# A change to a kernel

A Trainium2 kernel in raw Bass. Each change is traced through the code before it is run; then its result is given, and at the end why.

## The inputs

From the reference program:

~~~python
kernel_name = 'mk_vit_tower_postln_d1_tok_img1024_r4_4dbc27'
~~~

The reference program's inputs, by name, type and shape:

~~~text
x: float32 [8, 3, 256, 256]
L0_tok_scharr: float32 [2, 1, 3, 3]
L0_attn_Wq: float32 [256, 256]
L0_attn_bq: float32 [256]
L0_attn_Wk: float32 [256, 256]
L0_attn_bk: float32 [256]
L0_attn_Wv: float32 [256, 256]
L0_attn_bv: float32 [256]
L0_ffn_Wr: float32 [256, 8]
L0_ffn_W1: float32 [8, 256, 1024]
L0_ffn_W2: float32 [8, 1024, 256]
~~~

## The kernel

This version passes the check below. Parts that the changes do not touch are left out, as marked.

~~~python
from contextlib import ExitStack
import numpy as np
import concourse.bass as bass
from concourse import mybir
P = 128
ALU = mybir.AluOpType
ACT = mybir.ActivationFunctionType
AX_X = mybir.AxisListType.X
F32 = mybir.dt.float32
F32R = mybir.dt.float32r
BF16 = mybir.dt.bfloat16
U32 = mybir.dt.uint32
GRAY = (0.2989, 0.587, 0.114)
EPS = 1e-5
MASKED = -3.0e38
CAP_FACTOR = 1.25
NOWHERE = 1 << 20
def vit_tower_kernel(
    nc: bass.Bass,
    x: bass.AP,
    scharr: bass.AP,
    Wq: bass.AP,
# ... lines 23 to 31 left out
):
    B, CH, S, D = x.shape
    E, _, F = W1.shape
    DC, SC, FC = D // P, S // P, F // P
    T = B * S
    CAP = int(CAP_FACTOR * T / E)
    TAPS = 3
    REACH = P + 2
    SPAN = P + 4
    PAD_COLS = D + TAPS - 1
    ROW = D + 2
    SLOTS = [(i, min(P, CAP - i)) for i in range(0, CAP, P)]
    NS = len(SLOTS)
    SCALE = float(D) ** -0.5
    assert D == 2 * P and S == 2 * P and CH == 3 and F % P == 0
    dispatched = nc.dram_tensor("dispatched", [E * CAP, ROW], F32, kind="Internal").ap()
    out_rows = out.rearrange("b s d -> (b s) d")
    with ExitStack() as ctx:
        def sb(name, shape, dt=F32):
            return ctx.enter_context(nc.sbuf_tensor(name, shape, dt))
        def sem(name):
            return ctx.enter_context(nc.semaphore(name))
        bank = [ctx.enter_context(nc.psum_tensor(f"bank{i}", [P, 512], F32)) for i in range(8)]
        BIAS_OUT = 64
# ... lines 56 to 59 left out
        TAP_COLS = 2 * TAPS * TAPS
# ... lines 61 to 65 left out
        minus_half = sb("minus_half", [P, 4])
# ... lines 67 to 78 left out
        VG, XG, VCOLS = D, D + E, D + 2 * E + 2
        side = sb("side", [P, DC, VCOLS - D])
        const_gate = sb("const_gate", [P, E])
        WCOLS = DC * F + FC * D
        PIECE = WCOLS // 4
# ... lines 84 to 88 left out
        def halves(start, *dims):
            n = int(np.prod(dims))
            names = "abc"[:len(dims)]
            cut = f"p ({' '.join(names)}) -> p {' '.join(names)}"
            sizes = dict(zip(names, dims))
            return [t[:, start:start + n].rearrange(cut, **sizes) for t in (attn_hi, attn_lo)]
# ... lines 95 to 98 left out
        GRAY_AT = 3 * DC * S + DC * (D + VCOLS)
# ... lines 100 to 102 left out
        BAND = TAPS * 2 * SPAN
# ... lines 104 to 106 left out
        PIX, MASK, EIN = 2 * CH * SC * D, TAPS * SPAN, E * NS * ROW
# ... lines 108 to 112 left out
        red = sb("red", [P, 2, SC, D])
        tokens_mem = sb("tokens_mem", [P, max(12 * D, 4 * NS * D)])
        edges_abs = tokens_mem[:, 0:4 * D].rearrange("p (c f s) -> p c f s", c=DC, f=2)
        xT = sb("xT", [P, 2, DC, S])
# ... lines 117 to 139 left out
        TR = 3
# ... lines 141 to 156 left out
        slot = sb("slot", [P, TR, SC], U32)
        ein = images[:, 0:EIN].rearrange("p (e j r) -> p e j r", e=E, j=NS)
        einT_hi = sb("einT_hi", [P, 2, DC, CAP], F32R)
        einT_lo = sb("einT_lo", [P, 2, DC, CAP], F32R)
        def hidden_halves(n):
            if n >= FC * (E - 1) + 2:
                c = slice((n % FC) * CAP, (n % FC + 1) * CAP)
                return w_hi[:, E % 2, c], w_lo[:, E % 2, c]
            return h_hi[:, n % 3, :], h_lo[:, n % 3, :]
        h_hi = sb("h_hi", [P, 3, CAP], F32R)
        h_lo = sb("h_lo", [P, 3, CAP], F32R)
        sums = sb("sums", [P, DC, CAP])
        slot_index = tokens_mem[:, 8 * D:8 * D + CAP]
        placed = sb("placed", [P, SC])
        def pick(b, s):
            return sums[:, s, :] if b == B - 1 else tokens_mem[:, s * CAP:(s + 1) * CAP]
        SUM_BANKS, TURNED, LAST_BANKS = (4, 5), ((2, 0), (2, D), (6, 0)), (3, 7, 4)
        y = tokens_mem[:, 0:2 * NS * D].rearrange("p (b j d) -> p b j d", b=2, j=NS)
        ystats = sb("ystats", [P, NS, 6])
        ymv = sb("ymv", [P, NS, 2])
        yve = sb("yve", [P, NS])
        ynmean = sb("ynmean", [P, NS])
        yrstd = sb("yrstd", [P, 2, NS])
        ynmr = sb("ynmr", [P, 2, NS])
        z = tokens_mem[:, 2 * NS * D:4 * NS * D].rearrange("p (b j d) -> p b j d", b=2, j=NS)
        taps_in = sem("taps_in")
        wr_in = sem("wr_in")
        mean_done = sem("mean_done")
        pick_ready = sem("pick_ready")
        early_turned = sem("early_turned")
        blue_ready = sem("blue_ready")
        warm_ready = sem("warm_ready")
        wr_centred = sem("wr_centred")
        gate_in_ready = sem("gate_in_ready")
        tallied = sem("tallied")
        row_ready = sem("row_ready")
        taps_spread = sem("taps_spread")
        scaled_ready = sem("scaled_ready")
        part_ready = sem("part_ready")
        bias_in = sem("bias_in")
        consts_in = sem("consts_in")
        attn_w_in = sem("attn_w_in")
        wv_in = sem("wv_in")
        still_ready = sem("still_ready")
        w_in = [sem(f"w_in{i}") for i in range(2)]
        pix_in = [sem(f"pix_in{i}") for i in range(2)]
        first_pix = sem("first_pix")
        blanked = sem("blanked")
        rows_out = [sem(f"rows_out{i}") for i in range(TR)]
        lone_out = [sem(f"lone_out{i}") for i in range(2)]
        ein_in = [sem(f"ein_in{i}") for i in range(E)]
        z_out = [sem(f"z_out{i}") for i in range(2)]
        pool_const = sem("pool_const")
        pool_step = sem("pool_step")
# ... lines 211 to 267 left out
        yrstd_ready = sem("yrstd_ready")
        z_ready = sem("z_ready")
        block = ctx.enter_context(nc.Block())
        dispatched_w = dispatched.rearrange("(k p) r -> p k r", p=P)
        BLANKS = 4
        KB = E * CAP // P // BLANKS
        L = B - 1
        @block.sync
        def _(sp):
            def load_picture(b):
                if b >= 2:
                    sp.wait_ge(gray_ready, b - 1)
                sp.dma_start(pix[:, b % 2].rearrange("p c s d -> p (c s) d"),
                             x[b].rearrange("c (s p) d -> p (c s) d", p=P)).then_inc(pix_in[b % 2], 16)
            def load_first(e):
                if e >= 2:
                    sp.wait_ge(w_lo_ready, 4 * (e - 1))
                sp.dma_start(w_raw[:, e % 2, 0:DC * F].rearrange("p (c f) -> p c f", c=DC),
                             W1[e].rearrange("(c p) f -> p c f", p=P)).then_inc(w_in[e % 2], 16)
            def load_second(e):
                sp.dma_start(w_raw[:, e % 2, DC * F:WCOLS].rearrange("p (c d) -> p c d", c=FC),
                             W2[e].rearrange("(c p) d -> p c d", p=P)).then_inc(w_in[e % 2], 16)
            def store_lone(b):
                sp.wait_ge(lone_ready, b + 1)
                sp.dma_start(out_rows[b * S:(b + 1) * S].rearrange("(s p) d -> p s d", p=P), lone[:, b % 2]
                             ).then_inc(lone_out[b % 2], 16)
            def load_rows(e):
                full = CAP // P
                sp.dma_start(ein[:, e, 0:full, :],
                             dispatched[e * CAP:e * CAP + full * P].rearrange("(j p) r -> p j r", p=P)
                             ).then_inc(ein_in[e], 16)
                sp.dma_start(ein[0:CAP - full * P, e, full, :],
                             dispatched[e * CAP + full * P:(e + 1) * CAP]).then_inc(ein_in[e], 16)
            def fill_table(k):
                sp.dma_start(dispatched_w[:, k * KB:(k + 1) * KB, :],
                             blank[:, :].unsqueeze(1).broadcast_to([P, KB, ROW])).then_inc(blanked, 16)
# ... lines 304 to 340 left out
            for i in range(2):
                sp.wait_ge(lone_out[i], 16 * (B // 2))
                sp.wait_ge(z_out[i], 16 * NS * (E // 2))
        @block.gpsimd
        def _(pool):
            steps = [0]
            def step(ins):
                steps[0] += 1
                ins.then_inc(pool_step, 1)
            def settle():
                pool.wait_ge(pool_step, steps[0])
            def link(ins):
                step(ins)
                settle()
# ... lines 355 to 384 left out
            settle()
            pool.memset(minus_half[:, 0:4], -0.5).then_inc(pool_const, 1)
            def scale_rows(b):
                pool.wait_ge(var_ready, b + 1)
                if b >= 2:
                    pool.wait_ge(t_ready, SC * (b - 1))
                    pool.wait_ge(lexp_ready, b - 1)
                link(pool.tensor_tensor(rstd[:, b % 2], ve[:, :], minus_half[:, 0:SC], ALU.pow))
                pool.tensor_tensor(nmr[:, b % 2], nmean[:, :], rstd[:, b % 2], ALU.mult).then_inc(rstd_ready, 1)
            def number_rows(b):
                if b >= TR:
                    pool.wait_ge(rows_out[b % TR], 16 * SC * (b // TR))
                step(pool.tensor_copy(trow[:, b % TR, :, D + 1:D + 2].bitcast(U32),
                                      token_id[:, SC * b:SC * b + SC].unsqueeze(2)))
            def scale_lone(b):
                link(pool.tensor_tensor(v2[:, :], rstd[:, b % 2], rstd[:, b % 2], ALU.mult))
                link(pool.tensor_tensor(v2n[:, :], v2[:, :], mv[:, :, 1], ALU.mult))
                link(pool.tensor_scalar(v2e[:, :], v2n[:, :], 1.0, EPS / 4, ALU.mult, ALU.add))
                if b >= 2:
                    pool.wait_ge(lone_ready, b - 1)
                pool.tensor_tensor(lone_scale[:, b % 2], v2e[:, :], minus_half[:, 0:SC], ALU.pow
                                   ).then_inc(lone_scale_ready, 1)
            def gate_tokens(b):
                pool.wait_ge(rowc_ready, b + 1)
                if b >= 2:
                    pool.wait_ge(onehot_ready, b - 1)
                pool.tensor_tensor(gate_in[:, b % 2], val[:, b % 2, :, XG:XG + E],
                                   const_gate[:, :].unsqueeze(1).broadcast_to([P, SC, E]), ALU.add
                                   ).then_inc(gate_in_ready, 1)
            def tally(b):
                pool.wait_ge(onehot_ready, b + 1)
                if b >= 1:
                    pool.wait_ge(tallied, b)
                link(pool.tensor_tensor(onehots[:, b + 1, :], onehots[:, b, :], onehot[:, b % 2, 0, :], ALU.add))
                pool.tensor_tensor(onehots[:, b + 1, :], onehots[:, b + 1, :], onehot[:, b % 2, 1, :], ALU.add
                                   ).then_inc(tallied, 1)
            def scatter(b):
                pool.wait_ge(slot_ready, b + 1)
                pool.wait_ge(factor_ready, b + 1)
                settle()
                if b == 0:
                    pool.wait_ge(blanked, 16 * BLANKS)
                if b == L - 1:
                    pool.wait_ge(ein_in[0], 32)
                for s in range(SC):
                    pool.indirect_dma_start(
                        dispatched, bass.IndirectOffsetOnAxis(ap=slot[:, b % TR, s:s + 1], axis=0),
                        trow[:, b % TR, s, :], None, bounds_check=E * CAP - 1, oob_is_err=False
                    ).then_inc(rows_out[b % TR], 16)
            def add_blue(b):
                pool.wait_ge(blue_ready, b - 1)
                pool.wait_ge(warm_ready, b - 1)
                pool.tensor_tensor(red[:, b % 2], red[:, b % 2], pix[:, b % 2, 2], ALU.add).then_inc(gray_ready, 1)
# ... lines 438 to 455 left out
            def scale_out(e):
                pool.wait_ge(yvar_ready, e + 1)
                if e >= 2:
                    pool.wait_ge(z_ready, e - 1)
                link(pool.tensor_tensor(yrstd[:, e % 2], yve[:, :], minus_half[:, 0:NS], ALU.pow))
                pool.tensor_tensor(ynmr[:, e % 2], ynmean[:, :], yrstd[:, e % 2], ALU.mult).then_inc(yrstd_ready, 1)
            def scatter_tile(e, j):
                n = SLOTS[j][1]
                pool.indirect_dma_start(
                    out_rows, bass.IndirectOffsetOnAxis(ap=ein[0:n, e, j, D + 1:D + 2].bitcast(U32), axis=0),
                    z[0:n, e % 2, j, :], None, bounds_check=T - 1, oob_is_err=False
                ).then_inc(z_out[e % 2], 16)
            def scatter_out(e):
                if e == 0:
                    for i in range(2):
                        pool.wait_ge(lone_out[i], 16 * (B // 2))
                pool.wait_ge(z_ready, e + 1)
                for j in range(NS):
                    scatter_tile(e, j)
            for e in range(E - 1):
                scale_out(e)
                if e < E - 2:
                    scatter_out(e)
            def scale_last(j):
                e, c = E - 1, slice(j, j + 1)
                pool.wait_ge(yvar_ready, E + j)
                link(pool.tensor_tensor(yrstd[:, e % 2, c], yve[:, c], minus_half[:, c], ALU.pow))
                pool.tensor_tensor(ynmr[:, e % 2, c], ynmean[:, c], yrstd[:, e % 2, c], ALU.mult
                                   ).then_inc(yrstd_ready, 1)
            scale_last(0)
            scatter_out(E - 2)
            for j in range(NS):
                if j + 1 < NS:
                    scale_last(j + 1)
                pool.wait_ge(z_ready, E + j)
                scatter_tile(E - 1, j)
        @block.scalar
        def _(act):
            def scale_blue(b):
                act.wait_ge(pix_in[b % 2], 16 * (b // 2 + 1))
                act.activation(pix[:, b % 2, 2], pix[:, b % 2, 2], ACT.Copy, scale=GRAY[2] / GRAY[0]
                               ).then_inc(blue_ready, 1)
            def gray_high(b):
                act.wait_ge(gray_ready, b + 1)
                if b >= 2:
                    act.wait_ge(conv_done, DC * (b - 1))
                act.activation(gray_hi[:, b % 2, :, 1:D + 1], red[:, b % 2], ACT.Copy).then_inc(gray_hi_ready, 1)
            def band_high():
                act.wait_ge(band_ready, 2)
                act.activation(band_hi[:, :, :, :], band[:, :, :, :], ACT.Copy).then_inc(band_hi_ready, 1)
            def edges(b, c):
                if b >= 1:
                    act.wait_ge(xT_ready, b)
                act.wait_ge(conv_done, DC * b + c + 1)
                act.activation(edges_abs[:, c].rearrange("p f s -> p (f s)"), bank[c][:, :], ACT.Abs
                               ).then_inc(edges_ready, 1)
            def tokens_high(b):
                act.wait_ge(xT_ready, b + 1)
                if b >= 2:
                    act.wait_ge(scores_done, b - 1)
                act.activation(xT_hi[:, b % 2], xT[:, b % 2], ACT.Copy).then_inc(xT_hi_ready, 1)
            def project_keys(b):
                act.wait_ge(y_done, b + 1)
                if b >= 1:
                    act.wait_ge(scores_done, b)
                for c in range(DC):
                    ins = act.activation(yT_hi[:, c, :], bank[3][:, c * S:(c + 1) * S], ACT.Identity,
                                         bias=key_bias[:, c:c + 1])
                ins.then_inc(yT_hi_ready, 1)
            def project_values(b):
                act.wait_ge(v_done, b + 1)
                if b >= 2:
                    act.wait_ge(attn_done, b - 1)
                    act.wait_ge(gate_in_ready, b - 1)
                for s in range(SC):
                    act.activation(val[:, b % 2, s, :], bank[s][:, 0:VCOLS - 2], ACT.Copy)
            def row_constant(b):
                if b >= 1:
                    act.wait_ge(nbias_ready, SC * b)
                for s in range(SC):
                    ins = act.activation(rowc[:, s:s + 1], bank[s][:, VCOLS - 2:VCOLS - 1], ACT.Identity,
                                         bias=bias_dot[:, 0:1], scale=SCALE)
                ins.then_inc(rowc_ready, 1)
            def probs(b):
                if b >= 1:
                    act.wait_ge(pT_done, b)
                for s in range(SC):
                    n = (s + 1) * P
                    act.wait_ge(nbias_ready, SC * b + s + 1)
                    ins = act.activation(prob[:, s, 0:n], score[:, s, 0:n], ACT.Exp, bias=nbias[:, s:s + 1],
                                         scale=-1.0, accum_out=psumr[:, b % 2, s:s + 1])
                ins.then_inc(probs_ready, 1)
            def prob_t(b):
                act.wait_ge(pT_done, b + 1)
                if b >= 1:
                    act.wait_ge(attn_done, b)
                act.activation(probT[:, :], bank[7][:, 0:S + P], ACT.Copy).then_inc(probT_ready, 1)
            def norm_rows(b):
                act.wait_ge(rstd_ready, b + 1)
                if b >= TR:
                    act.wait_ge(rows_out[b % TR], 16 * SC * (b // TR))
                for s in range(SC):
                    act.activation(trow[:, b % TR, s, 0:D], resid[:, b % 2, s, :], ACT.Identity,
                                   bias=nmr[:, b % 2, s:s + 1], scale=rstd[:, b % 2, s:s + 1]).then_inc(t_ready, 1)
            def norm_lone(b):
                act.wait_ge(lone_scale_ready, b + 1)
                act.wait_ge(t_ready, SC * (b + 1))
                if b >= 2:
                    act.wait_ge(lone_out[b % 2], 16 * (b // 2))
                for s in range(SC):
                    ins = act.activation(lone[:, b % 2, s, :], trow[:, b % TR, s, 0:D], ACT.Copy,
                                         scale=lone_scale[:, b % 2, s:s + 1])
                ins.then_inc(lone_ready, 1)
            def route_exp(b):
                act.wait_ge(lsub_ready, b + 1)
                if b >= 1:
                    act.wait_ge(factor_ready, b)
                for s in range(SC):
                    ins = act.activation(lexp[:, s, :], lsub[:, s, :], ACT.Exp, scale=rstd[:, b % 2, s:s + 1],
                                         accum_out=lsum[:, s:s + 1])
                ins.then_inc(lexp_ready, 1)
            def split_high(n):
                e, k = divmod(n, 4)
                c = slice(k * PIECE, (k + 1) * PIECE)
                act.wait_ge(w_in[e % 2], 32 * (e // 2 + 1))
                if e >= 2:
                    act.wait_ge(h_used, FC * (e - 1))
                act.activation(w_hi[:, e % 2, c], w_raw[:, e % 2, c], ACT.Copy).then_inc(w_hi_ready, 1)
# ... lines 584 to 588 left out
            for dx in range(TAPS):
                for f in range(2):
                    tap = f * TAPS * TAPS + dx
                    ins = act.activation(band[:, dx, f, :], tap_mask[:, 0], ACT.Copy, scale=half_taps[:, tap:tap + 1])
                ins.then_inc(part_ready, 1)
            band_high()
# ... lines 595 to 604 left out
            for i in range(B):
# ... lines 606 to 610 left out
                if i + 2 < B:
                    scale_blue(i + 2)
                else:
                    split_high(i + 2 - B)
                if i >= 2:
# ... lines 616 to 633 left out
            def ein_t(e):
                if e >= 2:
                    act.wait_ge(h_done, FC * (e - 1))
                for c, b in enumerate((3, 7) if e else (0, 1)):
                    act.wait_ge(einT_done, DC * e + c + 1)
                    act.activation(einT_hi[:, e % 2, c, :], bank[b][:, 0:CAP], ACT.Copy).then_inc(einT_hi_ready, 1)
            def hidden(e, j):
                n = FC * e + j
                act.wait_ge(h_done, n + 1)
                if n >= 3:
                    act.wait_ge(h_used, min(n - 2, FC * (E - 1)))
                act.activation(hidden_halves(n)[0], bank[n % 2][:, 0:CAP], ACT.Relu).then_inc(h_hi_ready, 1)
            def store_sums(e):
                if e >= 1:
                    act.wait_ge(turned, e)
                for c in range(DC):
                    if c < DC - 1:
                        act.wait_ge(chunk_done, (DC - 1) * e + c + 1)
                    else:
                        act.wait_ge(h_used, FC * (e + 1))
                    act.activation(sums[:, c, :], bank[SUM_BANKS[c]][:, 0:CAP], ACT.Copy).then_inc(sum_ready, 1)
            def norm_out(e):
                act.wait_ge(yrstd_ready, e + 1)
                if e >= 2:
                    act.wait_ge(z_out[e % 2], 16 * NS * (e // 2))
                for j, (_, n) in enumerate(SLOTS):
                    ins = act.activation(z[0:n, e % 2, j, :], y[0:n, e % 2, j, :], ACT.Identity,
                                         bias=ynmr[0:n, e % 2, j:j + 1], scale=yrstd[0:n, e % 2, j:j + 1])
                ins.then_inc(z_ready, 1)
            ein_t(0)
            for e in range(E):
                for j in range(FC):
                    hidden(e, j)
                    if j == 0:
                        split_high(4 * e + 3)
                    if e >= 1 and j == 1:
                        store_sums(e - 1)
                    if e >= 2 and j == 2:
                        norm_out(e - 2)
                    if e == E - 1 and j == 7:
                        norm_out(e - 1)
                    if e + 1 < E:
                        if j in (3, 4, 7):
                            split_high(4 * (e + 1) + (3, 4, 7).index(j))
                        if j == 5:
                            ein_t(e + 1)
            e = E - 1
            act.wait_ge(z_out[e % 2], 16 * NS * (e // 2))
            for j, (_, n) in enumerate(SLOTS):
                act.wait_ge(yrstd_ready, E + j)
                act.activation(z[0:n, e % 2, j, :], y[0:n, e % 2, j, :], ACT.Identity,
                               bias=ynmr[0:n, e % 2, j:j + 1], scale=yrstd[0:n, e % 2, j:j + 1]
                               ).then_inc(z_ready, 1)
        @block.vector
        def _(dve):
            steps = [0]
            def step(ins):
                steps[0] += 1
                ins.then_inc(dve_step, 1)
            def settle():
                dve.wait_ge(dve_step, steps[0])
            def link(ins):
                step(ins)
                settle()
            def make_gray(b):
                dve.wait_ge(pix_in[b % 2], 16 * (b // 2 + 1))
                link(dve.scalar_tensor_tensor(red[:, b % 2], pix[:, b % 2, 1], GRAY[1] / GRAY[0], pix[:, b % 2, 0],
                                              ALU.mult, ALU.add))
                dve.scalar_tensor_tensor(red[:, b % 2], pix[:, b % 2, 2], GRAY[2] / GRAY[0], red[:, b % 2],
                                         ALU.mult, ALU.add).then_inc(gray_ready, 1)
            def red_and_green(b):
                dve.wait_ge(pix_in[b % 2], 16 * (b // 2 + 1))
                dve.scalar_tensor_tensor(red[:, b % 2], pix[:, b % 2, 1], GRAY[1] / GRAY[0], pix[:, b % 2, 0],
                                         ALU.mult, ALU.add).then_inc(warm_ready, 1)
            def gray_low(b):
                dve.wait_ge(gray_hi_ready, b + 1)
                dve.tensor_tensor(gray_lo[:, b % 2, :, 1:D + 1], red[:, b % 2],
                                  gray_hi[:, b % 2, :, 1:D + 1].bitcast(F32), ALU.subtract).then_inc(gray_lo_ready, 1)
            def make_band(dx):
                dve.wait_ge(part_ready, dx + 1)
                for dy in range(1, TAPS):
                    for f in range(2):
                        tap = (f * TAPS + dy) * TAPS + dx
                        ins = dve.scalar_tensor_tensor(band[:, dx, f, :], tap_mask[:, dy], half_taps[:, tap:tap + 1],
                                                       band[:, dx, f, :], ALU.mult, ALU.add)
                        if dx < TAPS - 1 or dy < TAPS - 1:
                            step(ins)
                        else:
                            ins.then_inc(band_ready, 1)
                    if dy < TAPS - 1:
                        settle()
            dve.memset(one_row[:, :], 1.0).then_inc(row_ready, 1)
            dve.memset(xT_hi[:, 0].bitcast(F32), 1.0).then_inc(still_ready, 1)
            dve.wait_ge(taps_spread, 1)
            dve.tensor_scalar(half_taps[:, :], bank[4][:, 0:TAP_COLS], 0.5 * GRAY[0], None, ALU.mult).then_inc(scaled_ready, 1)
            dve.wait_ge(mask_ready, TAPS)
            dve.wait_ge(scaled_ready, 1)
# ... lines 731 to 733 left out
            dve.wait_ge(first_pix, 16)
            link(dve.scalar_tensor_tensor(red[:, 0, 0], pix[:, 0, 1, 0], GRAY[1] / GRAY[0], pix[:, 0, 0, 0],
                                          ALU.mult, ALU.add))
            step(dve.scalar_tensor_tensor(red[:, 0, 0], pix[:, 0, 2, 0], GRAY[2] / GRAY[0], red[:, 0, 0],
                                          ALU.mult, ALU.add))
            dve.wait_ge(pix_in[0], 16)
            link(dve.scalar_tensor_tensor(red[:, 0, 1], pix[:, 0, 1, 1], GRAY[1] / GRAY[0], pix[:, 0, 0, 1],
                                          ALU.mult, ALU.add))
            dve.scalar_tensor_tensor(red[:, 0, 1], pix[:, 0, 2, 1], GRAY[2] / GRAY[0], red[:, 0, 1],
                                     ALU.mult, ALU.add).then_inc(gray_ready, 1)
            gray_low(0)
            dve.wait_ge(band_hi_ready, 1)
            dve.tensor_tensor(band_lo[:, :, :, :], band[:, :, :, :], band_hi[:, :, :, :].bitcast(F32), ALU.subtract
                              ).then_inc(band_lo_ready, 1)
            def tokens(b):
                dve.wait_ge(edges_ready, DC * (b + 1))
                if b >= 2:
                    dve.wait_ge(scores_done, b - 1)
                dve.tensor_tensor(xT[:, b % 2], edges_abs[:, :, 0, :], edges_abs[:, :, 1, :], ALU.add
                                  ).then_inc(xT_ready, 1)
            def tokens_low(b):
                dve.wait_ge(xT_hi_ready, b + 1)
                dve.tensor_tensor(xT_lo[:, b % 2], xT[:, b % 2], xT_hi[:, b % 2].bitcast(F32), ALU.subtract
                                  ).then_inc(xT_lo_ready, 1)
            def split_low(n):
                e, k = divmod(n, 4)
                c = slice(k * PIECE, (k + 1) * PIECE)
                dve.wait_ge(w_hi_ready, n + 1)
                dve.tensor_tensor(w_lo[:, e % 2, c], w_raw[:, e % 2, c], w_hi[:, e % 2, c].bitcast(F32),
                                  ALU.subtract).then_inc(w_lo_ready, 1)
            def residual_in(b, s):
                if s == 0:
                    dve.wait_ge(xnat_done, b + 1)
                if b == 0 and s == 0:
                    dve.wait_ge(consts_in, 48)
                ins = dve.tensor_tensor(xb[:, b % 2, s, :], bank[2][:, s * D:(s + 1) * D], bvb[:, :], ALU.add)
                step(ins) if s < SC - 1 else ins.then_inc(xb_ready, 1)
            def keys_low(b):
                dve.wait_ge(yT_hi_ready, b + 1)
                for c in range(DC):
                    ins = dve.scalar_tensor_tensor(yT_lo[:, c, :], bank[3][:, c * S:(c + 1) * S],
                                                   key_bias[:, c:c + 1], yT_hi[:, c, :].bitcast(F32),
                                                   ALU.add, ALU.subtract)
                    if c < DC - 1:
                        step(ins)
                ins.then_inc(yT_ready, 1)
            def softmax_max(b):
# ... lines 781 to 789 left out
                for s in range(SC):
                    dve.wait_ge(nmax_ready, SC * b + s + 1)
                    dve.tensor_scalar(nbias[:, s:s + 1], nmax[:, s:s + 1], rowc[:, s:s + 1], rowc[:, s:s + 1],
                                      ALU.subtract, ALU.add).then_inc(nbias_ready, 1)
            def softmax_sum(b):
                dve.wait_ge(probs_ready, b + 1)
                step(dve.reciprocal(rinv[:, b % 2, :], psumr[:, b % 2, :]))
            def residual(b):
                dve.wait_ge(attn_done, b + 1)
                settle()
                dve.wait_ge(xb_ready, b + 1)
                if b >= 2:
                    dve.wait_ge(t_ready, SC * (b - 1))
                for s, at in enumerate((7, 5)):
                    dve.scalar_tensor_tensor(resid[:, b % 2, s, :], bank[at][:, 0:D],
                                             rinv[:, b % 2, s:s + 1], xb[:, b % 2, s, :], ALU.mult, ALU.add
                                             ).then_inc(resid_ready, 1)
            def moments(b):
                for s in range(SC):
                    dve.wait_ge(resid_ready, SC * b + s + 1)
                    step(dve.bn_stats(stats[:, s, :], resid[:, b % 2, s, :]))
                if b >= 1:
                    dve.wait_ge(lone_scale_ready, b)
                settle()
                for s in range(SC):
                    step(dve.bn_aggr(mv[:, s, :], stats[:, s, :]))
                settle()
                step(dve.tensor_scalar(nmean[:, :], mv[:, :, 0], -1.0, None, ALU.mult))
                dve.tensor_scalar(ve[:, :], mv[:, :, 1], EPS, None, ALU.add).then_inc(var_ready, 1)
            def route(b):
                dve.wait_ge(attn_done, b + 1)
# ... lines 821 to 829 left out
                if b >= 1:
                    dve.wait_ge(lexp_ready, b)
                dve.tensor_tensor(lsub[:, :, :], gate[:, :, :], peak, ALU.subtract).then_inc(lsub_ready, 1)
                settle()
                link(dve.tensor_tensor(hrank[:, :, :], hit[:, :, :], rank[:, :, :], ALU.mult))
# ... lines 835 to 840 left out
            def factor(b):
                dve.wait_ge(lexp_ready, b + 1)
                dve.reciprocal(trow[:, b % TR, :, D], lsum[:, :]).then_inc(factor_ready, 1)
# ... lines 844 to 891 left out
            dve.tensor_tensor(wvT_lo[:, :, D:VCOLS], side[:, :, :], wvT_hi[:, :, D:VCOLS].bitcast(F32),
                              ALU.subtract).then_inc(setup_ev, 1)
            dve.wait_ge(pool_const, 3)
            for i in range(B):
# ... lines 896 to 926 left out
            def ein_t(e):
                for c, b in enumerate((3, 7) if e else (0, 1)):
                    dve.wait_ge(einT_hi_ready, DC * e + c + 1)
                    ins = dve.tensor_tensor(einT_lo[:, e % 2, c, :], bank[b][:, 0:CAP],
                                            einT_hi[:, e % 2, c, :].bitcast(F32), ALU.subtract)
                    ins.then_inc(einT_ready, 1)
            def hidden(e, j):
                n = FC * e + j
                dve.wait_ge(h_hi_ready, n + 1)
                hi, lo = hidden_halves(n)
                dve.scalar_tensor_tensor(lo, bank[n % 2][:, 0:CAP], 0.0, hi.bitcast(F32), ALU.max, ALU.subtract
                                         ).then_inc(h_ready, 1)
            def expert_out(e):
                if e >= 2:
                    dve.wait_ge(z_ready, e - 1)
                dve.wait_ge(turned, e + 1)
                if e == 0:
                    dve.wait_ge(ein_in[0], 64)
                for j, (_, n) in enumerate(SLOTS):
                    at, o = TURNED[j]
                    dve.scalar_tensor_tensor(y[0:n, e % 2, j, :], bank[at][0:n, o:o + D],
                                             ein[0:n, e, j, D:D + 1], ein[0:n, e, j, 0:D],
                                             ALU.mult, ALU.add).then_inc(y_ready, 1)
            def expert_stats(e):
                for j, (_, n) in enumerate(SLOTS):
                    dve.wait_ge(y_ready, NS * e + j + 1)
                    step(dve.bn_stats(ystats[0:n, j, :], y[0:n, e % 2, j, :]))
            def expert_var(e):
                if e >= 1:
                    dve.wait_ge(yrstd_ready, e)
                settle()
                for j, (_, n) in enumerate(SLOTS):
                    step(dve.bn_aggr(ymv[0:n, j, :], ystats[0:n, j, :]))
                settle()
                step(dve.tensor_scalar(ynmean[:, :], ymv[:, :, 0], -1.0, None, ALU.mult))
                settle()
                dve.tensor_scalar(yve[:, :], ymv[:, :, 1], EPS, None, ALU.add).then_inc(yvar_ready, 1)
            ein_t(0)
            for e in range(E):
                for j in range(FC):
                    hidden(e, j)
                    if j in (0, 1):
                        split_low(4 * e + 2 + j)
                    if e >= 1:
                        if j == 3:
                            expert_out(e - 1)
                        if j == (7 if e < E - 1 else 4):
                            expert_stats(e - 1)
                        if j == (7 if e < E - 1 else 5):
                            expert_var(e - 1)
                    if e + 1 < E:
                        if j in (4, 6):
                            split_low(4 * (e + 1) + (j - 4) // 2)
                        if j == 5:
                            ein_t(e + 1)
            e = E - 1
            dve.wait_ge(yrstd_ready, e)
            for j, (_, n) in enumerate(SLOTS):
                dve.wait_ge(last_done, j + 1)
                dve.scalar_tensor_tensor(y[0:n, e % 2, j, :], bank[LAST_BANKS[j]][0:n, 0:D],
                                         ein[0:n, e, j, D:D + 1], ein[0:n, e, j, 0:D],
                                         ALU.mult, ALU.add).then_inc(y_ready, 1)
                dve.wait_ge(y_ready, NS * e + j + 1)
                link(dve.bn_stats(ystats[0:n, j, :], y[0:n, e % 2, j, :]))
                link(dve.bn_aggr(ymv[0:n, j, :], ystats[0:n, j, :]))
                step(dve.tensor_scalar(ynmean[:, j:j + 1], ymv[:, j, 0:1], -1.0, None, ALU.mult))
                dve.tensor_scalar(yve[:, j:j + 1], ymv[:, j, 1:2], EPS, None, ALU.add).then_inc(yvar_ready, 1)
                settle()
        @block.tensor
        def _(pe):
            def product(to, a, b, first, last):
                (ah, al), (bh, bl) = a, b
                pe.matmul(to, ah, bh, start=first, stop=False)
                pe.matmul(to, ah, bl, start=False, stop=False)
                return pe.matmul(to, al, bh, start=False, stop=last)
            def setup_keys():
                pe.wait_ge(attn_w_in, 16 * 2)
                for c in range(DC):
                    for k in range(DC):
                        ins = pe.matmul(bank[3][:, c * D:(c + 1) * D], wq[:, k, c * P:(c + 1) * P],
                                        wk[:, k, :], start=(k == 0), stop=(k == DC - 1))
                ins.then_inc(setup_mm, 1)
            def setup_biases():
                pe.wait_ge(bias_in, 16 * 2)
                pe.wait_ge(scaled_ready, 1)
                for c in range(DC):
                    for k in range(DC):
                        pe.matmul(bank[4][:, c:c + 1], wk[:, k, c * P:(c + 1) * P], bqc[:, k:k + 1],
                                  start=(k == 0), stop=(k == DC - 1))
                for c in range(DC):
                    for k in range(DC):
                        pe.matmul(bank[4][:, DC + c:DC + c + 1], wq[:, k, c * P:(c + 1) * P], bkc[:, k:k + 1],
# ... lines 1019 to 1023 left out
            def setup_values():
                pe.wait_ge(pool_const, 1)
                pe.wait_ge(wv_in, 16)
                for c in range(DC):
                    for k in range(DC):
                        ins = pe.transpose(bank[2][:, c * D + k * P:c * D + (k + 1) * P],
                                           wv[:, k, c * P:(c + 1) * P], ident[:, :])
                ins.then_inc(setup_mm, 1)
                pe.wait_ge(wr_in, 16)
                for k in range(DC):
                    ins = pe.matmul(bank[5][:, 0:E], avg[:, :], wr[:, k, :], start=(k == 0), stop=(k == DC - 1))
                ins.then_inc(mean_done, 1)
# ... lines 1036 to 1048 left out
            def convolve(b, c, terms=range(3)):
# ... lines 1050 to 1055 left out
                for t in terms:
# ... lines 1057 to 1059 left out
                    for dx in range(TAPS):
                        if b == 0 and c == 0 and dx == 0 and t != 1:
                            pe.wait_ge(band_hi_ready if t == 0 else band_lo_ready, 1)
                        for s in range(SC):
                            first, last = t == dx == s == 0, t == dx == TAPS - 1 and s == SC - 1
# ... lines 1065 to 1070 left out
            def project_keys(b):
                pe.wait_ge(xT_hi_ready, b + 1)
                if b >= 1:
                    pe.wait_ge(yT_ready, b)
                for t, (half, of_x) in enumerate(((wqk_hi, xT_hi), (wqk_lo, xT_hi), (wqk_hi, xT_lo))):
                    if t == 2:
                        pe.wait_ge(xT_lo_ready, b + 1)
# ... lines 1078 to 1083 left out
            def tokens_as_rows(b):
                pe.wait_ge(xT_ready, b + 1)
                if b >= 1:
                    pe.wait_ge(xb_ready, b)
                for s in range(SC):
                    for c in range(DC):
                        ins = pe.transpose(bank[2][:, s * D + c * P:s * D + (c + 1) * P],
                                           xT[:, b % 2, c, s * P:(s + 1) * P], ident[:, :])
                ins.then_inc(xnat_done, 1)
            def project_values(b):
                if b == 0:
                    pe.wait_ge(setup_ev, 2)
                pe.wait_ge(edges_ready, DC * (b + 1))
                for s in range(SC):
                    t = slice(s * P, (s + 1) * P)
                    for k in range(DC):
                        ins = product(bank[s][:, 0:VCOLS], (xT_hi[:, b % 2, k, t], xT_lo[:, b % 2, k, t]),
                                      (wvT_hi[:, k, :], wvT_lo[:, k, :]), k == 0, k == DC - 1)
                ins.then_inc(v_done, 1)
# ... lines 1103 to 1116 left out
            def prob_t(b):
                pe.wait_ge(probs_ready, b + 1)
                if b >= 1:
                    pe.wait_ge(resid_ready, SC * b)
                    pe.wait_ge(onehot_ready, b)
                pe.transpose(bank[7][:, 0:P], prob[:, 0, 0:P], ident[:, :])
                pe.transpose(bank[7][:, P:2 * P], prob[:, 1, 0:P], ident[:, :])
                pe.transpose(bank[7][:, 2 * P:3 * P], prob[:, 1, P:2 * P], ident[:, :]).then_inc(pT_done, 1)
            def attend(b):
                pe.wait_ge(probT_ready, b + 1)
                pe.matmul(bank[7][:, 0:XG], probT[:, 0:P], val[:, b % 2, 0, 0:XG], start=True, stop=True)
                pe.matmul(bank[5][:, 0:XG], probT[:, P:2 * P], val[:, b % 2, 0, 0:XG], start=True, stop=False)
                pe.matmul(bank[5][:, 0:XG], probT[:, 2 * P:3 * P], val[:, b % 2, 1, 0:XG], start=False, stop=True
                          ).then_inc(attn_done, 1)
            def count(b):
                pe.wait_ge(onehot_ready, b + 1)
                if b >= 1:
                    pe.wait_ge(tallied, b)
                    pe.wait_ge(slot_ready, b)
                o, acc = 0, bank[4]
                pe.matmul(acc[:, o:o + E], ones[:, :], onehots[:, b, :], start=True, stop=False)
                pe.matmul(acc[:, o:o + E], tri[:, :], onehot[:, b % 2, 0, :], start=False, stop=True)
                pe.matmul(acc[:, o + E:o + 2 * E], ones[:, :], onehots[:, b, :], start=True, stop=False)
                pe.matmul(acc[:, o + E:o + 2 * E], ones[:, :], onehot[:, b % 2, 0, :], start=False, stop=False)
                pe.matmul(acc[:, o + E:o + 2 * E], tri[:, :], onehot[:, b % 2, 1, :], start=False, stop=True
                          ).then_inc(count_done, 1)
            def keep_warm(n):
                for _ in range(n):
                    pe.matmul(bank[3][:, :], xT_hi[:, 0, 0, 0:P], xT_hi[:, 0].rearrange("p c s -> p (c s)"),
                              start=True, stop=True)
# ... lines 1147 to 1175 left out
            def place(b):
                if b == L - 1:
                    pe.wait_ge(rowc_ready, B)
                for c in range(DC):
                    for s in range(SC):
                        pe.wait_ge(pick_ready, SC * (b - L + 1) + s + 1)
                        pe.wait_ge(t_ready, SC * b + s + 1)
                        ins = pe.matmul(bank[c][:, 0:CAP], trow[:, b % TR, s, c * P:(c + 1) * P], pick(b, s),
                                        start=(b == L - 1 and s == 0), stop=(b == L and s == SC - 1),
                                        skip_group_check=True)
                    if b == L:
                        ins.then_inc(einT_done, 1)
            def early_turn():
                pe.wait_ge(ein_in[0], 32)
                for c in range(DC):
                    for j, (o, n) in enumerate(SLOTS):
                        ins = pe.matmul(bank[c][:, o:o + n], ein[0:n, 0, j, c * P:(c + 1) * P], ident[0:n, 0:n],
                                        start=False, stop=False, skip_group_check=True)
                ins.then_inc(early_turned, 1)
# ... lines 1195 to 1198 left out
            def ein_t(e):
                pe.wait_ge(ein_in[e], 32)
                pe.wait_ge(einT_ready, DC * e)
                for c, b in enumerate((3, 7)):
                    for j, (o, n) in enumerate(SLOTS):
                        ins = pe.transpose(bank[b][:, o:o + n], ein[0:n, e, j, c * P:(c + 1) * P],
                                           ident[0:n, 0:n])
                    ins.then_inc(einT_done, 1)
# ... lines 1207 to 1219 left out
            def wait_hidden(e, j):
                pe.wait_ge(h_ready, FC * e + j + 1)
                if j % 4 == 0:
                    pe.wait_ge(w_lo_ready, 4 * e + 3 + j // 4)
            def halves_of_hidden(n, cols):
                return [half[:, cols] for half in hidden_halves(n)]
            def halves_of_second(e, first, end):
                return w_hi[:, e % 2, first:end], w_lo[:, e % 2, first:end]
            def expert_out(e, j):
                n = FC * e + j
                wait_hidden(e, j)
                w = DC * F + j * D
                for c in range(DC):
                    if j == 0 and e >= 1:
                        pe.wait_ge(sum_ready, DC * (e - 1) + c + 1)
                    ins = product(bank[SUM_BANKS[c]][:, 0:CAP], halves_of_second(e, w + c * P, w + (c + 1) * P),
                                  halves_of_hidden(n, slice(0, CAP)), j == 0, j == FC - 1)
                    if j == FC - 1 and c < DC - 1:
                        ins.then_inc(chunk_done, 1)
                ins.then_inc(h_used, 1)
            def turn_out(e):
                pe.wait_ge(sum_ready, DC * (e + 1))
                if e >= 1:
                    pe.wait_ge(y_ready, NS * e)
                for i, (o, m) in enumerate(SLOTS):
                    to, at = TURNED[i]
                    for c in range(DC):
                        ins = pe.transpose(bank[to][0:m, at + c * P:at + (c + 1) * P], sums[:, c, o:o + m],
                                           ident[:, :])
                ins.then_inc(turned, 1)
            def last_tile(i, j):
                o, m = SLOTS[i]
                w = DC * F + j * D
                ins = product(bank[LAST_BANKS[i]][0:m, 0:D], halves_of_hidden(FC * (E - 1) + j, slice(o, o + m)),
                              halves_of_second(E - 1, w, w + D), j == 0, j == FC - 1)
                if j == FC - 1:
                    ins.then_inc(last_done, 1)
# ... lines 1257 to 1276 left out
_INS = ['x', 'L0_tok_scharr', 'L0_attn_Wq', 'L0_attn_bq', 'L0_attn_Wk', 'L0_attn_bk', 'L0_attn_Wv', 'L0_attn_bv',
        'L0_ffn_Wr', 'L0_ffn_W1', 'L0_ffn_W2']
_OUTS = [((8, 256, 256), 'float32')]
def kernel(**inputs):
# ... lines 1281 to 1286 left out
    for name in _INS:
        a = _np.ascontiguousarray(inputs[name])
        arrays[f"in_{name}_dram"] = a
        args.append(nc.dram_tensor(f"in_{name}_dram", a.shape, _mybir.dt.from_np(a.dtype), kind="ExternalInput").ap())
    for i, (shape, dtype) in enumerate(_OUTS):
        dt = _mybir.dt.from_np(_np.dtype(dtype))
        args.append(nc.dram_tensor(f"out_{i}_dram", shape, dt, kind="ExternalOutput").ap())
# ... lines 1294 to 1298 left out
~~~

## The check

Each version is built for the chip and then run in the instruction-level simulator with its race detector on. The run must end, and the outputs must be finite and agree with the reference within bounds. A version can fail by a data race, a semaphore race, a deadlock, NaN or inf, wrong values, a read of memory that it has not written, or a refusal by the build. The simulator fills memory that was never written with NaN and refuses most reads of bytes that still belong to an earlier tile.

## Change 1, to the kernel above

~~~diff
--- before.py
+++ after.py
@@ -479,16 +479,19 @@
             def scale_last(j):
                 e, c = E - 1, slice(j, j + 1)
                 pool.wait_ge(yvar_ready, E + j)
-                link(pool.tensor_tensor(yrstd[:, e % 2, c], yve[:, c], minus_half[:, c], ALU.pow))
-                pool.tensor_tensor(ynmr[:, e % 2, c], ynmean[:, c], yrstd[:, e % 2, c], ALU.mult
-                                   ).then_inc(yrstd_ready, 1)
+                pool.tensor_tensor(yrstd[:, e % 2, c], yve[:, c], minus_half[:, c], ALU.pow).then_inc(yrstd_ready, 1)
+            def scatter_late(n):
+                pool.wait_ge(z_ready, E - 1 + n)
+                scatter_tile(E - 2 + n // NS, n % NS)
+            scatter_late(0)
+            scatter_late(1)
             scale_last(0)
-            scatter_out(E - 2)
-            for j in range(NS):
-                if j + 1 < NS:
-                    scale_last(j + 1)
-                pool.wait_ge(z_ready, E + j)
-                scatter_tile(E - 1, j)
+            scatter_late(2)
+            scatter_late(3)
+            scale_last(1)
+            scatter_late(4)
+            scale_last(2)
+            scatter_late(5)
         @block.scalar
         def _(act):
             def scale_blue(b):
@@ -659,7 +662,8 @@
                 for j, (_, n) in enumerate(SLOTS):
                     ins = act.activation(z[0:n, e % 2, j, :], y[0:n, e % 2, j, :], ACT.Identity,
                                          bias=ynmr[0:n, e % 2, j:j + 1], scale=yrstd[0:n, e % 2, j:j + 1])
-                ins.then_inc(z_ready, 1)
+                    if e == E - 2 or j == NS - 1:
+                        ins.then_inc(z_ready, 1)
             ein_t(0)
             for e in range(E):
                 for j in range(FC):
@@ -677,13 +681,6 @@
                             split_high(4 * (e + 1) + (3, 4, 7).index(j))
                         if j == 5:
                             ein_t(e + 1)
-            e = E - 1
-            act.wait_ge(z_out[e % 2], 16 * NS * (e // 2))
-            for j, (_, n) in enumerate(SLOTS):
-                act.wait_ge(yrstd_ready, E + j)
-                act.activation(z[0:n, e % 2, j, :], y[0:n, e % 2, j, :], ACT.Identity,
-                               bias=ynmr[0:n, e % 2, j:j + 1], scale=yrstd[0:n, e % 2, j:j + 1]
-                               ).then_inc(z_ready, 1)
         @block.vector
         def _(dve):
             steps = [0]
@@ -970,9 +967,9 @@
                     if e >= 1:
                         if j == 3:
                             expert_out(e - 1)
+                        if j == (7 if e < E - 1 else 3):
+                            expert_stats(e - 1)
                         if j == (7 if e < E - 1 else 4):
-                            expert_stats(e - 1)
-                        if j == (7 if e < E - 1 else 5):
                             expert_var(e - 1)
                     if e + 1 < E:
                         if j in (4, 6):
@@ -981,6 +978,7 @@
                             ein_t(e + 1)
             e = E - 1
             dve.wait_ge(yrstd_ready, e)
+            dve.wait_ge(z_out[e % 2], 16 * NS * (e // 2))
             for j, (_, n) in enumerate(SLOTS):
                 dve.wait_ge(last_done, j + 1)
                 dve.scalar_tensor_tensor(y[0:n, e % 2, j, :], bank[LAST_BANKS[j]][0:n, 0:D],
@@ -989,9 +987,10 @@
                 dve.wait_ge(y_ready, NS * e + j + 1)
                 link(dve.bn_stats(ystats[0:n, j, :], y[0:n, e % 2, j, :]))
                 link(dve.bn_aggr(ymv[0:n, j, :], ystats[0:n, j, :]))
-                step(dve.tensor_scalar(ynmean[:, j:j + 1], ymv[:, j, 0:1], -1.0, None, ALU.mult))
                 dve.tensor_scalar(yve[:, j:j + 1], ymv[:, j, 1:2], EPS, None, ALU.add).then_inc(yvar_ready, 1)
-                settle()
+                dve.wait_ge(yrstd_ready, E + j)
+                dve.tensor_scalar(z[0:n, e % 2, j, :], y[0:n, e % 2, j, :], ymv[0:n, j, 0:1],
+                                  yrstd[0:n, e % 2, j:j + 1], ALU.subtract, ALU.mult).then_inc(z_ready, 1)
         @block.tensor
         def _(pe):
             def product(to, a, b, first, last):
~~~

### Trace

**Step 1, the hunks.**
- Pool, `scale_last`: the `ynmr` product goes. The `pow` into `yrstd` carries `yrstd_ready`.
- Pool, tail: `scatter_late(n)` waits `z_ready >= E - 1 + n` and stores one tile. The order is 0, 1, `scale_last(0)`, 2, 3, `scale_last(1)`, 4, `scale_last(2)`, 5.
- Scalar, `norm_out`: for `e == E - 2` every tile increments `z_ready`; otherwise only the last one does.
- Scalar, tail: normalisation of the last expert goes, with its waits on `z_out` and `yrstd_ready`.
- Vector, loop: for the last `e`, `expert_stats` moves to j=3 and `expert_var` to j=4.
- Vector, before the tail: a wait on `z_out[e % 2]` is added.
- Vector, tail: `ynmean` and the final `settle()` go. A `tensor_scalar` writes `z` and increments `z_ready`.

**Step 2, sizes.** T = 8·256 = 2048. `TURNED` has three entries, so NS=3. E=8 gives CAP=320 and tiles of 128, 128 and 64; E=8 is inferred and used for the numbers below. `WCOLS` is 4F, so `PIECE` is F columns, half of the W2 part. `wait_hidden` asks for piece `4 * e + 3 + j // 4`. With j//4 equal to 0 or 1 for the two W2 pieces, FC=8, and j=7 is the last hidden chunk.

**Step 3, `scale_last` operands.** Is `ynmr` still read for the last expert? The new Vector line uses `ymv[0:n, j, 0:1]` and `yrstd[0:n, e % 2, j:j + 1]`, giving (y − mean)·rstd, the same mathematics. Both pointer scalars are fp32 as one dtype requires, and all operands start at partition 0 in SBUF. `ymv` was written under `link(dve.bn_aggr(...))`, so it is complete. `y` is covered by the wait on `y_ready`. `yrstd` column j comes under `yrstd_ready >= E + j`: seven increments from `scale_out`, then one per `scale_last`, so 8, 9, 10. These agree.

**Step 4, reuse of small buffers.** Can `scale_last(0)` overwrite `yrstd[:, 1, 0]` while Scalar reads it for expert 5? `norm_out(5)` ends with `z_ready`=6, and `scatter_late(0)` has already required 7. That read is over. Can the tail's `yve` write meet Pool's read for expert 6? `dve.wait_ge(yrstd_ready, e)` requires 7, which follows the product of `scale_out(6)`; that product follows the linked `pow`. `ymv` reads by the earlier `yve` write are ordered by the same chain through `yvar_ready`. With `settle()` gone, the next trip writes only other columns.

**Step 5, the `z` slot.** Expert 7 writes `z[:, 1]`, last stored for expert 5. The wait is 16·3·3 = 144, and experts 1, 3 and 5 give exactly that. `scatter_out(5)` is issued in Pool's loop, since 5 < E−2 = 6, and needs `z_ready >= 6`, from `norm_out(5)` at Scalar's e=7, j=2. Nothing there depends on Vector's tail, so no cycle appears.

**Step 6, moved stats.** For e=7, j=3 runs `expert_out(6)`, then `expert_stats(6)`. Each tile has `dve.wait_ge(y_ready, NS * e + j + 1)`, so the same-engine read is protected. `expert_var(6)` at j=4 first waits `yrstd_ready >= 6` and settles. Pool reaches `scale_out(5)` without needing anything later from Vector. This closes.

**Step 7, counts of `z_ready`.** `norm_out(0..5)` gives 6. `norm_out(6)` gives 7, 8 and 9 after tiles 0, 1 and 2. Vector gives 10, 11 and 12, if it comes after. Pool's waits are 7, 8, 9, 10, 11, 12 for tiles (6,0), (6,1), (6,2), (7,0), (7,1), (7,2). The totals match. Two engines now increment one semaphore, so the question is whether every Vector increment is ordered after Scalar's ninth.

**Step 8, Vector's first increment.** It follows these waits:
- `last_done >= 1`;
- `yrstd_ready >= 7`, then 8;
- `z_out[1] >= 144`;
- its own `y_ready` and `dve_step`.

`yrstd_ready`=8 comes from `scale_last(0)`. Pool issues that after `scatter_late(1)`, which waited `z_ready >= 8`, meaning only tiles (6,0) and (6,1) of expert 6 are complete. `scatter_late(2)`, the wait for 9, comes after `scale_last(0)`. This edge therefore does not cover Scalar's tile (6,2).

**Step 9, does `last_done` cover it?** Matrix tiles for expert 7 need the hidden halves up to chunk 7, and so Scalar's `hidden(7, 7)`. In Scalar's loop `hidden(e, j)` precedes `if e == E - 1 and j == 7: norm_out(e - 1)`. The three normalisations of expert 6 are issued after that Relu. Completion of the Relu says nothing about them. If FC were larger, a later Relu would follow `norm_out(6)`, but step 2 fixes FC at 8. `z_out[1]` concerns experts 1, 3 and 5, and `yrstd_ready >= 7` is only an input of `norm_out(6)`. No chain orders tile (6,2) before Vector's increment.

**Step 10, following the bad order.** Start with `z_ready`=8. Pool issues the `pow`, Vector writes `z[:, 1, 0]` and increments to 9 while Scalar's activation on `z[0:64, 0, 2]` is pending. Pool's wait for 9 passes on Vector's increment. `scatter_tile(6, 2)` may then read `z` before Scalar has written it. The engines are unsynchronised apart from semaphores, as the Trainium skill's Big Picture page states, so Scalar's likely lead in time is no order. Wait 9 can be met by either of two increments, and the read of tile (6,2) loses its ordering with it.

**Step 11, the other waits.** Waits 7 and 8 precede `scale_last(0)`, so only Scalar can meet them. Wait 10 is sound: Vector's second increment needs `yrstd_ready` 9 from `scale_last(1)`, issued after that wait, so 10 needs all nine of Scalar's plus one. Waits 11 and 12 are likewise fixed. The final Sync waits of 16·3·4 = 192 per `z_out` are reached. Lines of `hidden` for PE and the tail schedule are partly left out, but `last_done` comes from matrix work that has no printed wait on `z_ready`.

**Step 12, weighing.** Values, operands, counts and progress hold. The fault is the wait `z_ready >= 9` in `scatter_late(2)`, which Scalar's last increment and Vector's first can each satisfy with nothing ordering the two. The unordered `z` read follows from it and ranks second. The forecast is a semaphore race report on `z_ready`.

Verdict before the run: it fails with a semaphore race (chance of passing: 10 in 100).

### Result

The version failed with a semaphore race.

~~~text
SemaphoreRace: DVE (I-2362) increments semaphore 200:z_ready from 9 to 10 and is not ordered after Pool (I-562)'s wait for it >= 9, which can be met by Activation (I-1332) (incremented it to 9) and also by this update: on hardware the wait may pass after either.
~~~

## Trying a fix

Steps 8 to 10 found this: Activation's increment to 9 is tile (6,2), Pool's wait for 9 is `scatter_late(2)`, and DVE's update is Vector's first `z` write. Vector must first wait for Scalar's ninth increment; doing so there keeps Pool's new interleaving intact.

~~~diff
--- before.py
+++ after.py
@@ -990,4 +990,5 @@
                 dve.tensor_scalar(yve[:, j:j + 1], ymv[:, j, 1:2], EPS, None, ALU.add).then_inc(yvar_ready, 1)
                 dve.wait_ge(yrstd_ready, E + j)
+                dve.wait_ge(z_ready, E - 2 + NS + j)
                 dve.tensor_scalar(z[0:n, e % 2, j, :], y[0:n, e % 2, j, :], ymv[0:n, j, 0:1],
                                   yrstd[0:n, e % 2, j:j + 1], ALU.subtract, ALU.mult).then_inc(z_ready, 1)
~~~

The added waits are for 9, 10 and 11. The first needs all three tiles of `norm_out(6)`, so Vector's increment follows every increment that Pool's wait for 9 counts. The later two count Vector's own completed writes. `norm_out(6)` needs nothing from Vector's tail, so no cycle is visible. Counts and buffers stay as they were. The remaining risk is a second race, in a left-out line or the moved statistics, that the first report hid. Chance of passing: 88 in 100.

The patched version passed the check.

The pass confirms that the added wait closes the reported race and leaves no cycle; the patched version was not run on a chip. It cures the fault but adds more order than the data needs: Vector's first `z` write now waits for tile (6,2), data it does not use, so that overlap goes. The waits for 10 and 11 only add waits on Vector's own writes. "Vector must first wait" is too strong: a semaphore of Vector's own would also do.

## Why change 1 failed

The rule that decides the case: an increment that a wait for at least a count did not count, but that could meet it in place of one it counted, must be ordered after the wait or after the increments it counted. The message reports that Vector's increment breaks it. Before the change Scalar alone raised `z_ready`, so its program order fixed which tile each value stood for.

On a chip, tile (6,2) could be stored before Scalar has written it: the Trainium skill's Big Picture page says engines synchronise only through semaphores and calls unsynced access to the same memory a real hazard. The run reported the race and showed no wrong store.

The trace in hindsight. Steps 8 to 10 decided it, and they hold: `scale_last(0)` is released after the wait for 8, with nothing that orders Scalar's last tile. The message confirms the missing order and names both producers. The read of tile (6,2) that step 12 ranks second was not reported by itself, and the patched version orders it. FC=8 and E=8 were inferred from printed lines. Step 11's `last_done` remark leans on partly omitted PE lines. Its claim that waits 10 to 12 were sound is not tested by the message, which names only the wait for 9; the patched version passes with those Pool waits unchanged, but with added order on Vector.

To carry over. When a change makes a second engine increment an existing semaphore, check for each wait that every increment it does not count is ordered after the wait, or after the increments it counts, using the waits actually issued before that increment.
